# A change to a kernel

A Trainium2 kernel in raw Bass. Each change is traced through the code before it is run; then its result is given, and at the end why.

## The inputs

From the reference program:

~~~python
kernel_name = 'mk_seq_preln_d1_jaxref_r8_f7b0b5'
_drawn_inputs = setup_inputs
def setup_inputs(seed: int=0):
    np.random.seed(seed)
    _w = jnp.asarray
    def _L0_attn_setup():
        import jax, jax.numpy as jnp
        import numpy as np
        import math
        DIM, NHEAD, WINDOW = (128, 16, 128)
        DK = DIM // NHEAD
        key = jax.random.key(seed)
        k1, k2, k3 = jax.random.split(key, 3)
        x = jax.random.normal(k1, (4, 256, DIM), dtype=jnp.float32)
        w_qkv = jax.random.normal(k2, (3 * DIM, DIM), dtype=jnp.float32) * (1.0 / math.sqrt(DIM))
        w_proj = jax.random.normal(k3, (DIM, DIM), dtype=jnp.float32) * (1.0 / math.sqrt(DIM))
        return {'x': x, 'w_qkv': w_qkv, 'w_proj': w_proj}
    _L0_attn_in = _L0_attn_setup()
    def _L0_ffn_setup():
        import jax, jax.numpy as jnp
        import numpy as np
        TOPK = 8
        BN_EPS = 1e-05
        key = jax.random.key(seed)
        ks = jax.random.split(key, 5)
        b, n, d = (2, 128, 128)
        h, nk, kd = (8, 32, 128)
        ne = nk * nk
        scale = 0.02
        return {'inputs': jax.random.normal(ks[0], (b, n, d), jnp.float32), 'gamma': jnp.ones((d,), jnp.float32), 'beta': jnp.zeros((d,), jnp.float32), 'w_q': jax.random.normal(ks[1], (2 * h * kd, d), jnp.float32) * scale, 'keys': jax.random.normal(ks[2], (h, nk, 2, kd), jnp.float32) * scale, 'key_in': jax.random.normal(ks[3], (ne, d), jnp.float32) * scale, 'key_out': jax.random.normal(ks[4], (ne, d), jnp.float32) * scale}
    _L0_ffn_in = _L0_ffn_setup()
    _d = {'L0_attn_x': _L0_attn_in['x'], 'L0_attn_w_qkv': _L0_attn_in['w_qkv'], 'L0_attn_w_proj': _L0_attn_in['w_proj'], 'L0_ffn_gamma': _L0_ffn_in['gamma'], 'L0_ffn_beta': _L0_ffn_in['beta'], 'L0_ffn_w_q': _L0_ffn_in['w_q'], 'L0_ffn_keys': _L0_ffn_in['keys'], 'L0_ffn_key_in': _L0_ffn_in['key_in'], 'L0_ffn_key_out': _L0_ffn_in['key_out']}
    _x0 = _d['L0_attn_x']
    _d['L0_attn_x'] = jax.random.normal(jax.random.fold_in(jax.random.key(seed), 1), (16, 512, 128), dtype=_x0.dtype)
    del _x0
    return _d
def setup_inputs(seed=0):
    import zlib
    import numpy as np
    out = dict(_drawn_inputs(seed))
    spreads = {'L0_ffn_gamma': (1.0, 0.6), 'L0_ffn_beta': (0.0, 0.8)}
    factors = {'L0_ffn_w_q': 8.0, 'L0_ffn_keys': 8.0, 'L0_ffn_key_in': 8.0, 'L0_ffn_key_out': 8.0}
    for name, (base, spread) in spreads.items():
        noise = np.random.default_rng([zlib.crc32(name.encode()), seed]).standard_normal(out[name].shape)
        drawn = base * np.exp(spread * noise) if base else spread * noise
        out[name] = jnp.asarray(drawn.astype(out[name].dtype))
    for name, factor in factors.items():
        out[name] = (out[name] * factor).astype(out[name].dtype)
    return out
~~~

## The kernel

This version passes the check below. Parts that the changes do not touch are left out, as marked.

~~~python
from contextlib import ExitStack
import numpy as np
import concourse.bass as bass
from concourse import mybir
F32 = mybir.dt.float32
BF16 = mybir.dt.bfloat16
ACT = mybir.ActivationFunctionType
ALU = mybir.AluOpType
AX = mybir.AxisListType
P = 128
SEQS = 16
T = 512
TILES = T // P
H = 16
DK = P // H
EPS = 1e-5
TERMS = 9
KQ = TERMS * DK
SHIFT = 3
HT = H // 2 * TILES
TWO_ONES = float(np.array([0x3F803F80], np.uint32).view(np.float32)[0])
SLOT_V = 32
SLOT_PT = 1280
VSLOT = ((6, 1), (10, 1), (14, 1), (2, 2))
ASLOT = (3, 8)
VSUB = TILES * H // 2 * SLOT_V
def attention(nc, ctx, x, w_qkvT, w_projT, identb, band, w_q, keysT, idf, bnst, KM, extra, x1_out, x2T_out, first):
    def sb(name, shape, dt=F32):
        return ctx.enter_context(nc.sbuf_tensor(name, shape, dt))
    def ps(name, shape, dt=F32):
        return ctx.enter_context(nc.psum_tensor(name, shape, dt))
    def sem(name):
        return ctx.enter_context(nc.semaphore(name))
    xs = x.rearrange("(s i p) c -> s p i c", i=TILES, p=P)
    x1s = x1_out.rearrange("(s i p) c -> s p i c", i=TILES, p=P)
    x2Ts = x2T_out.rearrange("c (s n) -> s c n", n=T)
    q_parts = nc.dram_tensor("q_parts", (3, P, T), BF16, kind="Internal").ap()
    k_parts = nc.dram_tensor("k_parts", (3, P, T), BF16, kind="Internal").ap()
    m_parts = nc.dram_tensor("m_parts", (3, H, T), BF16, kind="Internal").ap()
    wq = sb("wq", [P, 3 * P])
    wp = sb("wp", [P, P])
    WQF = sb("WQF", [P, 2 * FH, P])
    KT = sb("KT", [P, 2 * FH * NK])
    idb = sb("idb", [P, P], BF16)
    bandb = sb("bandb", [P, 2 * P], BF16)
    xin = [sb(f"xin{b}", [P, TILES, P]) for b in range(2)]
    xres = sb("xres", [P, TILES, P])
    st6 = sb("st6", [P, TILES, 6])
    mv = sb("mv", [P, TILES, 2])
    ve = sb("ve", [P, TILES])
    half = sb("half", [P, TILES])
    rs = sb("rs", [P, TILES])
    xn = sb("xn", [P, TILES, P])
    xnT = [sb(f"xnT{b}", [P, T]) for b in range(2)]
# ... lines 55 to 58 left out
    Q = [sb(f"Q{b}", [P, H, T], BF16) for b in range(2)]
    K = [sb(f"K{b}", [P, H, T], BF16) for b in range(2)]
    V = [sb(f"V{b}", [P, 2 * VSUB + SLOT_V]) for b in range(2)]
    mx = sb("mx", [P, H, TILES])
    mp = sb("mp", [HT, 3, P], BF16)
    rm = sb("rm", [HT, P])
    PT = sb("PT", [P, 8, SLOT_PT])
    U = [sb(f"U{b}", [P, 2, T]) for b in range(2)]
    rec = sb("rec", [P, 2, 2 * H])
    A = sb("A", [P, TILES, P])
    AT = sb("AT", [P, T])
# ... lines 70 to 76 left out
    SX = ps("SX", [P, 2, 256])
    SY = ps("SY", [P, 2, 512])
    TX = ps("TX", [P, 2, 256])
    TY = ps("TY", [P, 2, 512])
    PV = ps("PV", [P, T])
    MB = ps("MB", [P, TILES, P])
    names = ("waits_passed max_parts_stored memory_loaded keys_merged keys_copied consts_loaded "
             "v_pads_set k_ones_set x_variance x_rstd x_loaded xn_ready xn_turned xnT_ready q_product "
             "q_part1 q_rest q_part2 q_part3 k_product k_part1 k_rest k_part2 k_part3 v_product "
# ... lines 86 to 91 left out
    S = {n: sem("a_" + n) for n in names}
    def steps(eng, do):
        for t in range(-1, SEQS + 2):
            do(t, t)
    SHARED = [(1, "mt1", -1, "max_rest", 2, 2), (3, "att0", -2, "att_normed", 2, 1), (4, "xnT", 1, "xnT_ready", 1, 1),
# ... lines 97 to 99 left out
    ORDER = [n for _, n, *_ in SHARED]
    def bank_free(pe, name, t, c):
        at = ORDER.index(name)
        for back in range(1, len(SHARED) + 1):
            j, dt = (at - back) % len(SHARED), -1 if back > at else 0
            _, _, off, sname, per, nth = SHARED[j]
            if 0 <= c + dt + off < SEQS:
                pe.wait_ge(S[sname], (t + dt + off) * per + nth)
                return
    def await_(eng, semaphore, count):
        eng.wait_ge(semaphore, count)
        eng.sem_inc(S["waits_passed"], 1)
    def v_slots(b):
        x = VSUB + SLOT_V // 2
        return V[b][:, 0:2 * x].rearrange("p (s x) -> p s x", s=2)[:, :, 0:VSUB].rearrange("p s (m w) -> p s m w", w=SLOT_V)
    block = ctx.enter_context(nc.Block())
    @block.sync
    def _(sp):
        sp.dma_start(xin[0][:, :, :], xs[0]).then_inc(S["x_loaded"], 16)
        for dst, src in ((wq[:, :], w_qkvT), (wp[:, :], w_projT), (idb[:, :], identb), (bandb[:, :], band)):
            sp.dma_start(dst, src).then_inc(S["consts_loaded"], 16)
        for dst, src in extra[:1]:
            sp.dma_start(dst, src).then_inc(S["consts_loaded"], 16)
        sp.wait_ge(S["x_loaded"], 16)
        sp.dma_start(xin[1][:, :, :], xs[1]).then_inc(S["x_loaded"], 16)
        sp.wait_ge(S["x_loaded"], 32)
        for dst, src in [(WQF[:, :, :], w_q.rearrange("(g k) d -> k g d", k=P)), (KT[:, :], keysT)] + extra[1:]:
            sp.dma_start(dst, src).then_inc(S["memory_loaded"], 16)
        def back(t, half_, b):
            hs = slice(8 * half_, 8 * half_ + 8)
            to = S["heads_0_7_loaded"] if half_ == 0 else S["heads_8_15_loaded"]
            for a in range(3):
                sp.dma_start(K[b][24 * a:24 * a + 24, hs, :],
                             k_parts.rearrange("a (d h) n -> (a d) h n", h=H)[:, hs, :]).then_inc(to, 16)
                for e in range(3):
                    r = 24 * a + 8 * e
                    sp.dma_start(Q[b][r:r + 8, hs, :],
                                 q_parts[a].rearrange("(d h) n -> d h n", h=H)[:, hs, :]).then_inc(to, 16)
        def shift_rows(t, half_, b):
            hs = slice(8 * half_, 8 * half_ + 8)
            sp.dma_start(m_parts[:, hs, :].rearrange("r h (i n) -> (h i) r n", n=P), mp[:, :, :]).then_inc(S["max_parts_stored"], 16)
            await_(sp, S["max_parts_stored"], 16 * (2 * t + half_ + 1))
            sp.dma_start(Q[b][KQ:KQ + 3, hs, :], m_parts[:, hs, :]).then_inc(S["max_rows_loaded"], 16)
        def step(t, c):
            if 0 <= c - 2 < SEQS:
                if c - 3 >= 0:
                    await_(sp, S["x1_ready"], t - 2)
                sp.dma_start(xres[:, :, :], xs[t - 2]).then_inc(S["residual_loaded"], 16)
            if 0 <= c - 1 < SEQS:
                await_(sp, S["max_part3"], (t - 1) * 2 + 2)
                shift_rows(t - 1, 1, (c - 1) % 2)
            if 0 <= c + 1 < SEQS:
                await_(sp, S["q_part3"], t + 2)
                if c >= 0:
                    await_(sp, S["heads_0_7_loaded"], 16 * 12 * (t + 1))
                    await_(sp, S["heads_8_15_loaded"], 16 * 12 * (t + 1))
                sp.dma_start(q_parts.rearrange("a p n -> p a n"), qp[:, :, :]).then_inc(S["q_stored"], 16)
                await_(sp, S["k_part3"], t + 2)
                sp.dma_start(k_parts.rearrange("a p n -> p a n"), kp[:, :, :]).then_inc(S["k_stored"], 16)
                await_(sp, S["q_stored"], 16 * (t + 2))
                await_(sp, S["k_stored"], 16 * (t + 2))
                if c - 1 >= 0:
                    await_(sp, S["inner_scoresT"], (t - 1) * H + 8)
                if c >= 0 and c + 2 < SEQS:
                    sp.dma_start(xin[c % 2][:, :, :], xs[t + 2]).then_inc(S["x_loaded"], 16)
                if c <= 0:
                    sp.wait_ge(S["k_ones_set"], c + 2)
                back(t + 1, 0, (c + 1) % 2)
            if 0 <= c < SEQS:
                await_(sp, S["max_part3"], t * 2 + 1)
                shift_rows(t, 0, c % 2)
            if 0 <= c - 2 < SEQS:
                if c == SEQS + 1:
                    x1_first, x2T_first = first
                    sp.wait_ge(S["x1_stored"], 16)
                    sp.dma_start(x1_first[:, :, :], x1s[0]).then_inc(S["first_loaded"], 16)
                    sp.wait_ge(S["x2T_stored"], 16)
                    sp.dma_start(x2T_first[:, :], x2Ts[0]).then_inc(S["first_loaded"], 16)
                await_(sp, S["x1_ready"], t - 1)
                sp.dma_start(x1s[t - 2], X1[:, :, :]).then_inc(S["x1_stored"], 16)
                await_(sp, S["x2T_ready"], t - 1)
                sp.dma_start(x2Ts[t - 2], X2T[:, :]).then_inc(S["x2T_stored"], 16)
            if 0 <= c + 1 < SEQS:
                if c - 1 >= 0:
                    await_(sp, S["inner_scoresT"], (t - 1) * H + 16)
                back(t + 1, 1, (c + 1) % 2)
# ... lines 186 to 190 left out
    def _(pool):
        nc.gpsimd.memset(half[:, :], -0.5).then_inc(S["v_pads_set"], 1)
        for b in range(2):
            nc.gpsimd.memset(V[b][:, :], 0.0).then_inc(S["v_pads_set"], 1)
        pool.wait_ge(S["v_pads_set"], 3)
        for b in range(2):
            nc.gpsimd.memset(v_slots(b)[:, :, :, DK:DK + 1], 1.0).then_inc(S["v_pads_set"], 1)
        def mask(out, pairs, stop_low):
            s = 1 if stop_low else -1
            return nc.gpsimd.affine_select(out=out, in_=out, compare_op=ALU.is_ge, fill=0.0, base=0,
                                           pattern=([[0, 2]] if pairs else []) + [[s, P]], channel_multiplier=-s)
        def step(t, c):
            for h in range(H):
                if h == 1 and 0 <= c + 1 < SEQS:
                    pool.wait_ge(S["x_variance"], t + 2)
                    nc.gpsimd.tensor_tensor(rs[:, :], ve[:, :], half[:, :], ALU.pow).then_inc(S["x_rstd"], 1)
                if 0 <= c - 1 < SEQS:
                    pt = PT[:, h % 8, :]
                    y = pt[:, 512:1280].rearrange("p (j n) -> p j n", j=2)
                    await_(pool, S["outer_exp"], (t - 1) * H + h + 1)
                    mask(pt[:, 128:256], False, False).then_inc(S["exp_masked"], 1)
                    mask(pt[:, 256:384], False, True).then_inc(S["exp_masked"], 1)
                    await_(pool, S["inner_exp"], (t - 1) * H + h + 1)
                    mask(y[:, :, 0:128], True, True).then_inc(S["exp_masked"], 1)
                    mask(y[:, :, 256:384], True, False).then_inc(S["exp_masked"], 1)
                if h == 13 and 0 <= c - 2 < SEQS:
                    pool.wait_ge(S["x1_variance"], t - 1)
                    nc.gpsimd.tensor_tensor(trs[:, :], te[:, :], half[:, :], ALU.pow).then_inc(S["x1_rstd"], 1)
        steps(pool, step)
    @block.scalar
    def _(act):
        act.wait_ge(S["v_pads_set"], 5)
        def step(t, c):
            b = c % 2
            for h in range(H):
                if h == 1 and 0 <= c - 1 < SEQS:
                    shift(t - 1, 2)
                if h == 9 and 0 <= c < SEQS:
                    shift(t, 1)
                if h == 4 and 0 <= c + 1 < SEQS:
                    act.wait_ge(S["xn_turned"], t + 2)
                    if c - 1 >= 0:
                        act.wait_ge(S["v_product"], t)
                    nc.scalar.copy(xnT[1 - b][:, :].rearrange("p (i n) -> p i n", n=P), MB[:, :, :]).then_inc(S["xnT_ready"], 1)
                for hh, nm, src, dst, r, sc in ((5, "q", MB, qp, rq, DK ** -0.5), (7, "k", MB, kp, rk, 1.0)):
                    if h == hh and 0 <= c + 1 < SEQS:
                        act.wait_ge(S[nm + "_product"], t + 2)
                        if c >= 0:
                            act.wait_ge(S[nm + "_stored"], 16 * (t + 1))
                        nc.scalar.mul(dst[:, 0, :].rearrange("p (i n) -> p i n", n=P), src[:, :, :], sc).then_inc(S[nm + "_part1"], 1)
                    if h == hh + 1 and 0 <= c + 1 < SEQS:
                        act.wait_ge(S[nm + "_rest"], t + 2)
                        nc.scalar.copy(dst[:, 1, :], r[:, :]).then_inc(S[nm + "_part2"], 1)
                if h == 8 and c == -1:
                    act.wait_ge(S["keys_merged"], 1)
                    nc.scalar.copy(KM[:, :], MB[:, :, :].rearrange("p i n -> p (i n)")).then_inc(S["keys_copied"], 1)
                if h == 13 and 0 <= c < SEQS:
                    act.wait_ge(S["v_product"], t + 1)
                    if c >= 2:
                        act.wait_ge(S["values_product"], (t - 1) * 4)
                    nc.scalar.copy(v_slots(b)[:, :, :, 0:DK], MB[:, :, :].rearrange("p (s i) (m d) -> p s (i m) d", s=2, d=DK)).then_inc(S["v_ready"], 1)
                for g, (sl, ds_) in enumerate(VSLOT):
                    if g % 2 and h == sl and 0 <= c - ds_ < SEQS:
                        act.wait_ge(S["values_product"], (t - ds_) * 4 + g + 1)
                        if c - ds_ >= 2:
                            act.wait_ge(S["att_turned"], (t - ds_ - 1) * 2)
                        nc.scalar.copy(U[(c - ds_) % 2][:, g // 2, :], PV[:, :]).then_inc(S["values_copied"], 1)
                if h == 11 and 0 <= c - 2 < SEQS:
                    act.wait_ge(S["attT_product"], t - 1)
                    nc.scalar.copy(AT[:, :].rearrange("p (i n) -> p i n", n=P), MB[:, :, :]).then_inc(S["attT_copied"], 1)
                if h == 15 and 0 <= c - 2 < SEQS:
                    act.wait_ge(S["x2_turned"], t - 1)
                    if c - 2 >= 1:
                        act.wait_ge(S["x2T_stored"], 16 * (t - 2))
                        act.wait_ge(S["bn_stats_ready"], t - 2)
                    nc.scalar.copy(X2T[:, :].rearrange("p (i n) -> p i n", n=P), MB[:, :, :]).then_inc(S["x2T_ready"], 1)
                if 0 <= c - 1 < SEQS:
                    pt = PT[:, h % 8, :]
                    n = (t - 1) * H + h + 1
                    act.wait_ge(S["outer_scoresT"], n)
                    if h >= 8:
                        act.wait_ge(S["values_product"], (t - 1) * 4 + (h - 8) // 4 + 1)
                    elif c - 1 >= 1:
                        act.wait_ge(S["values_product"], (t - 2) * 4 + 2 + h // 4 + 1)
                    nc.scalar.activation(pt[:, 0:512], TX[:, :, :].rearrange("p j n -> p (j n)"), ACT.Exp).then_inc(S["outer_exp"], 1)
                    act.wait_ge(S["inner_scoresT"], n)
                    nc.scalar.activation(pt[:, 512:1280].rearrange("p (j n) -> p j n", j=2), TY[:, :, 0:384], ACT.Exp).then_inc(S["inner_exp"], 1)
        def shift(s, nth):
            act.wait_ge(S["maxima_turned"], s * 2 + nth)
            prev = (s * 2 + nth - 1)
            if not isinstance(prev, int) or prev >= 1:
                act.wait_ge(S["max_rows_loaded"], prev * 16)
            nc.scalar.mul(mp[:, 0, :], MB[0:HT, 0, :], -1.0).then_inc(S["max_part1"], 1)
            act.wait_ge(S["max_rest"], s * 2 + nth)
            nc.scalar.copy(mp[:, 1, :], rm[:, :]).then_inc(S["max_part2"], 1)
        steps(act, step)
    @block.vector
    def _(dve):
        def stats(part, s, src, a6, av, ae, s1, s2, to):
            if part == 0:
                for i in range(TILES):
                    nc.vector.bn_stats(a6[:, i, :], src[:, i, :]).then_inc(s1, 1)
                return
            await_(dve, s1, (s + 1) * TILES)
            for i in range(TILES):
                nc.vector.bn_aggr(av[:, i, :], a6[:, i, :]).then_inc(s2, 1)
            dve.wait_ge(s2, (s + 1) * TILES)
            nc.vector.tensor_scalar(ae[:, :], av[:, :, 1], EPS, None, ALU.add).then_inc(to, 1)
        def norm(src, av, r, dst, to):
            for i in range(TILES):
                o = nc.vector.tensor_scalar(dst[:, i, :], src[:, i, :], av[:, i, 0:1], r[:, i:i + 1], ALU.subtract, ALU.mult)
            o.then_inc(to, 1)
        def shift(s, nth):
            dve.wait_ge(S["max_part1"], s * 2 + nth)
            nc.vector.scalar_tensor_tensor(out=rm[:, :], in0=MB[0:HT, 0, :], scalar=-1.0, in1=mp[:, 0, :],
                                           op0=ALU.mult, op1=ALU.subtract).then_inc(S["max_rest"], 1)
            dve.wait_ge(S["max_part2"], s * 2 + nth)
            nc.vector.tensor_tensor(mp[:, 2, :], rm[:, :], mp[:, 1, :], ALU.subtract).then_inc(S["max_part3"], 1)
        def step(t, c):
            b = c % 2
            for h in range(H):
                if 0 <= c < SEQS:
                    n = t * H + h + 1
                    dve.wait_ge(S["outer_scores"], n)
                    if h == 0 and c >= 1:
                        dve.wait_ge(S["maxima_turned"], t * 2 - 1)
                    if h == 8 and c >= 1:
                        dve.wait_ge(S["maxima_turned"], t * 2)
                    nc.vector.tensor_reduce(mx[:, h, 0:4:3], SX[:, :, :], AX.X, ALU.max).then_inc(S["outer_maxima"], 1)
                    dve.wait_ge(S["inner_scores"], n)
                    nc.vector.tensor_reduce(mx[:, h, 1:3], SY[:, :, 0:384], AX.X, ALU.max).then_inc(S["inner_maxima"], 1)
                if h == 1 and 0 <= c - 1 < SEQS:
                    shift(t - 1, 2)
                if h == 9 and 0 <= c < SEQS:
                    shift(t, 1)
                if h == 0 and 0 <= c + 1 < SEQS:
                    dve.wait_ge(S["x_loaded"], 16 * (t + 2))
                    stats(0, t + 1, xin[1 - b], st6, mv, ve, S["x_stats"], S["x_means"], S["x_variance"])
                if h == 1 and 0 <= c + 1 < SEQS:
                    stats(1, t + 1, xin[1 - b], st6, mv, ve, S["x_stats"], S["x_means"], S["x_variance"])
# ... lines 331 to 338 left out
                for hh, nm, dst, r, sc in ((5, "q", qp, rq, DK ** -0.5), (7, "k", kp, rk, 1.0)):
# ... lines 340 to 344 left out
                    if h == hh + 1 and 0 <= c + 1 < SEQS:
                        dve.wait_ge(S[nm + "_part2"], t + 2)
                        nc.vector.tensor_tensor(dst[:, 2, :], r[:, :], dst[:, 1, :], ALU.subtract).then_inc(S[nm + "_part3"], 1)
                for i, sl in enumerate(ASLOT):
                    if h == sl and 0 <= c - 2 < SEQS:
# ... lines 350 to 356 left out
                if h == 12 and 0 <= c - 2 < SEQS:
                    dve.wait_ge(S["projected"], t - 1)
                    dve.wait_ge(S["residual_loaded"], 16 * (t - 1))
                    if c - 2 >= 1:
                        dve.wait_ge(S["x1_stored"], 16 * (t - 2))
                    nc.vector.tensor_tensor(X1[:, :, :], MB[:, :, :], xres[:, :, :], ALU.add).then_inc(S["x1_ready"], 1)
                if h == 13 and 0 <= c - 2 < SEQS:
                    dve.wait_ge(S["x1_ready"], t - 1)
                    stats(0, t - 2, X1, t6, tv, te, S["x1_stats"], S["x1_means"], S["x1_variance"])
                    stats(1, t - 2, X1, t6, tv, te, S["x1_stats"], S["x1_means"], S["x1_variance"])
                if h == 14 and 0 <= c - 2 < SEQS:
                    dve.wait_ge(S["x1_rstd"], t - 1)
                    norm(X1, tv, trs, X2, S["x2_ready"])
            if 0 <= c - 2 < SEQS:
                dve.wait_ge(S["x2T_ready"], t - 1)
                nc.vector.bn_stats(bnst[:, t - 2, :] if isinstance(t, int) else bnst[:, bass.ds(t - 2, 1), :].rearrange("p o n -> p (o n)"), X2T[:, :]).then_inc(S["bn_stats_ready"], 1)
        steps(dve, step)
    @block.tensor
    def _(pe):
        pe.wait_ge(S["consts_loaded"], 80)
        pe.wait_ge(S["v_pads_set"], 5)
        HI, LO = bandb[:, 0:P], bandb[:, P:2 * P]
        def scores(t, c, h):
            b, n = c % 2, t * H + h + 1
            if h == 0:
                pe.wait_ge(S["heads_0_7_loaded"], 192 * (t + 1))
            if h == 8:
                pe.wait_ge(S["heads_8_15_loaded"], 192 * (t + 1))
            def tile(out, i, k0, k1, clear=True):
                pe.matmul(out, Q[b][0:KQ, h, i * P:(i + 1) * P], K[b][0:KQ, h, k0 * P:k1 * P],
                          start=clear, stop=False, skip_group_check=True)
            def outside(out, band_):
                return pe.matmul(out, idb[:, :], band_, start=False, stop=True, skip_group_check=True)
            if c > 0 or h > 0:
                pe.wait_ge(S["outer_maxima"], n - 1)
            tile(SX[:, 0, :], 0, 0, 2)
            tile(SX[:, 1, :], 3, 2, 4, False)
            outside(SX[:, :, :].rearrange("p j n -> p (j n)")[:, P:3 * P], bandb[:, :]).then_inc(S["outer_scores"], 1)
            if c > 0 or h > 0:
                pe.wait_ge(S["inner_maxima"], n - 1)
            for n, i in enumerate((1, 2)):
                tile(SY[:, n, 0:3 * P], i, i - 1, i + 2)
                outside(SY[:, n, 0:P], LO)
                o = outside(SY[:, n, 2 * P:3 * P], HI)
            o.then_inc(S["inner_scores"], 1)
        def scoresT(t, c, h):
            s = t - 1
            b, n = (c - 1) % 2, s * H + h + 1
            R = KQ + SHIFT
            if h == 0:
                pe.wait_ge(S["max_rows_loaded"], 32 * s + 16)
            if h == 8:
                pe.wait_ge(S["max_rows_loaded"], 32 * s + 32)
            def tile(out, j, q0, q1):
                return pe.matmul(out[:, 0:(q1 - q0) * P], K[b][0:R, h, j * P:(j + 1) * P], Q[b][0:R, h, q0 * P:q1 * P],
                                 start=True, stop=True, skip_group_check=True)
            if c > 1 or h > 0:
                pe.wait_ge(S["outer_exp"], n - 1)
            tile(TX[:, 0, :], 0, 0, 2)
            tile(TX[:, 1, :], 3, 2, 4).then_inc(S["outer_scoresT"], 1)
            if c > 1 or h > 0:
                pe.wait_ge(S["inner_exp"], n - 1)
            tile(TY[:, 0, :], 1, 0, 3)
            tile(TY[:, 1, :], 2, 1, 4).then_inc(S["inner_scoresT"], 1)
        SPAN = [(0, 0, 2), (512, 0, 3), (896, 1, 4), (256, 2, 4)]
        def values(s, c, g):
# ... lines 423 to 428 left out
            for j, (at, q0, q1) in enumerate(SPAN):
                for e in range(4):
                    h, slot = 4 * g + e, g % 2 * VSUB + (j * 8 + g // 2 * 4 + e) * SLOT_V
                    o = pe.matmul(PV[32 * e:32 * e + 32, q0 * P:q1 * P], V[b][:, slot:slot + SLOT_V],
                                  PT[:, h % 8, at:at + (q1 - q0) * P], start=(j == 0 and g % 2 == 0), stop=(j == 3 and g % 2 == 1),
                                  skip_group_check=True)
            o.then_inc(S["values_product"], 1)
        def step(t, c):
            b = c % 2
            for h in range(H):
                if 0 <= c < SEQS:
                    scores(t, c, h)
                if h == 1 and 0 <= c - 1 < SEQS:
                    bank_free(pe, "mt1", t, c)
                    pe.wait_ge(S["inner_maxima"], t * H)
                    pe.transpose(MB[0:HT, 0, :], mx[:, 8:16, :].rearrange("p h i -> p (h i)"), idf[:, :]).then_inc(S["maxima_turned"], 1)
                if h == 9 and 0 <= c < SEQS:
                    bank_free(pe, "mt0", t, c)
                    pe.wait_ge(S["inner_maxima"], t * H + 8)
                    pe.transpose(MB[0:HT, 0, :], mx[:, 0:8, :].rearrange("p h i -> p (h i)"), idf[:, :]).then_inc(S["maxima_turned"], 1)
                if h == 4 and 0 <= c + 1 < SEQS:
                    bank_free(pe, "xnT", t, c)
                    pe.wait_ge(S["xn_ready"], t + 2)
                    for i in range(TILES):
                        o = pe.transpose(MB[:, i, :], xn[:, i, :], idf[:, :])
                    o.then_inc(S["xn_turned"], 1)
                if h == 5 and 0 <= c + 1 < SEQS:
                    bank_free(pe, "q", t, c)
                    pe.wait_ge(S["xnT_ready"], t + 2)
                    pe.matmul(MB[:, :, :], wq[:, 0:P], xnT[1 - b][:, :], start=True, stop=True).then_inc(S["q_product"], 1)
                if h == 7 and 0 <= c + 1 < SEQS:
                    bank_free(pe, "k", t, c)
                    pe.matmul(MB[:, :, :], wq[:, P:2 * P], xnT[1 - b][:, :], start=True, stop=True).then_inc(S["k_product"], 1)
                if h == 8 and c == -1:
                    pe.wait_ge(S["memory_loaded"], 16 * (2 + len(extra) - 1))
                    pe.wait_ge(S["k_rest"], 1)
                    mb = MB[:, :, :].rearrange("p i n -> p (i n)")
# ... lines 466 to 505 left out
GROUPS = 16
GT = 4
GN = GT * P
FH = 8
NK = 32
NE = NK * NK
BLK = NE // P
TOPK = 8
CAND = 20
RING = 16
WRING = 8
EVEN_PARTS = ((), (), (), (), ((1, 0), (1, 1), (1, 2), (1, 3), (1, 4), (1, 5), (2, 0), (2, 1)), (), ((1, 6),), ((1, 7),))
ODD_PARTS = ((), (), ((1, 2),), ((1, 3),), ((1, 4), (1, 5)), (), ((1, 6),), ((1, 7),))
SIM0 = 2
SLOT_A, SLOT_OUT, SLOT_SIM, SLOT_B = 0, 2, 4, 6
COPY_B, COPY_A, COPY_OUT, COPY_SIM = 1, 3, 5, 7
def ffn(nc, ctx, x1, x2T, KM, key_in, key_out, gb, ident, bnst, first, out):
    def sb(name, shape, dt=F32):
        return ctx.enter_context(nc.sbuf_tensor(name, shape, dt))
    def ps(name, shape, dt=F32):
        return ctx.enter_context(nc.psum_tensor(name, shape, dt))
    def sem(name):
        return ctx.enter_context(nc.semaphore(name))
# ... lines 529 to 538 left out
    BNT = [sb(f"BNT{b}", [P, GN]) for b in range(2)]
    GE = [sb(f"GE{b}", [P, BLK, GN]) for b in range(2)]
    OUT = [sb(f"OUT{b}", [P, GT, P]) for b in range(2)]
    SIM = [sb(f"SIM{b}", [P, 2, FH, NK]) for b in range(4)]
    M8Y = [sb(f"M8Y{b}", [P, FH, TOPK]) for b in range(2)]
    CD = sb("CD", [P, FH, CAND])
    D8 = sb("D8", [P, FH, TOPK])
    E8 = sb("E8", [P, FH, TOPK])
    Z = sb("Z", [P, FH])
    LZ = sb("LZ", [P, FH])
    NB = [sb(f"NB{b}", [P, FH]) for b in range(2)]
    SUM = [sb(f"SUM{b}", [P, NE]) for b in range(RING)]
    W = [sb(f"W{b}", [P, NE]) for b in range(WRING)]
    CT = [sb(f"CT{b}", [P, BLK, P]) for b in range(2)]
    E = [ps(f"E{b}", [P, NE]) for b in range(2)]
    WT = ps("WT", [P, BLK, P])
    MB = ps("MB2", [P, GN])
    SMALL = ps("SMALL", [P, 4, FH, TOPK])
    M8X = [SMALL[:, b, :, :] for b in range(2)]
    TOP = [SMALL[:, 2 + b, :, :] for b in range(2)]
# ... lines 559 to 562 left out
    S = {n: sem("f_" + n) for n in names}
    def steps(eng, do):
        for g in range(GROUPS):
            do(g, g % 2, g < GROUPS - 1)
    def wait_pos(eng, s, v):
        if not isinstance(v, int) or v > 0:
            eng.wait_ge(s, v)
    def await_(eng, semaphore, count):
        eng.wait_ge(semaphore, count)
        eng.sem_inc(S["waits_passed"], 1)
    block = ctx.enter_context(nc.Block())
    @block.sync
    def _(sp):
        sp.sem_inc(S["x2T_loaded"], 16)
        sp.sem_inc(S["x1_loaded"], 16)
        def group(g, b, more):
            real = not (isinstance(g, int) and g == 0)
            if more:
                await_(sp, S["x2T_loaded"], (g + 1) * 16)
                if real:
                    await_(sp, S["bn_rows"], g)
                    await_(sp, S["expert_copied"], g * BLK)
                sp.dma_start(X2T[1 - b][:, :], x2Tg[g + 1]).then_inc(S["x2T_loaded"], 16)
            if real:
                store(g - 1, 1 - b)
            if more:
                await_(sp, S["x1_loaded"], (g + 1) * 16)
                sp.dma_start(X1[1 - b][:, :, :], x1g[g + 1]).then_inc(S["x1_loaded"], 16)
        def store(g, b):
            await_(sp, S["out_copied"], (g + 1) * GT)
            sp.dma_start(outg[g], OUT[b][:, :, :]).then_inc(S["out_stored"], 16)
            await_(sp, S["out_stored"], (g + 1) * 16)
        steps(sp, group)
        store(GROUPS - 1, 1)
    def pair_sums(eng, j, h, q):
        sx = SIM[q][:, 0, h, :].unsqueeze(2).broadcast_to([P, NK, NK])
        sy = SIM[q][:, 1, h, :].unsqueeze(1).broadcast_to([P, NK, NK])
        return eng.tensor_tensor(SUM[(q * FH + h) % RING][:, :].rearrange("p (i j) -> p i j", i=NK), sx, sy, ALU.add)
    def sum_buffer_free(eng, j, h):
        wait_pos(eng, S["weights_masked"], j * FH + h - RING + 1)
    @block.gpsimd
    def _(pool):
        nc.gpsimd.memset(hb[:, :], -0.5).then_inc(S["half_set"], 1)
        pool.wait_ge(S["half_set"], 1)
        pool.wait_ge(S["bn_variance"], 1)
        nc.gpsimd.tensor_tensor(rb[:, :], vb[:, :], hb[:, :], ALU.pow).then_inc(S["bn_rstd"], 1)
        def group(g, b, more):
            for k in range(GT):
                j = g * GT + k
                pool.wait_ge(S["sim_copied"], j + 1)
                for h in range(FH):
                    sum_buffer_free(pool, j, h)
                    pair_sums(nc.gpsimd, j, h, k).then_inc(S["pair_sums"], 1)
        steps(pool, group)
    @block.scalar
    def _(act):
        def sim_copy(j, q):
            act.wait_ge(S["sim_product"], j + 1)
            nc.scalar.copy(SIM[q][:, :, :, :].rearrange("p a h k -> p (a h k)"), MB[:, :]).then_inc(S["sim_copied"], 1)
        def gelus(g, b, half):
            act.wait_ge(S["expert_copied"], g * BLK + (half + 1) * 4)
            o = GE[b][:, 4 * half:4 * half + 4, :].rearrange("p e n -> p (e n)")
            nc.scalar.activation(o, o, ACT.Gelu).then_inc(S["gelu_ready"], 1)
            nc.scalar.preload_act_table_set("natural_log_exp_and_others")
        def o_copy(g, b, e):
            act.wait_ge(S["expert_product"], g * BLK + e + 1)
            nc.scalar.copy(GE[b][:, e, :], MB[:, :]).then_inc(S["expert_copied"], 1)
        def bnt(g, b):
            act.wait_ge(S["x2T_loaded"], (g + 1) * 16)
            nc.scalar.activation(BNT[b][:, :], X2T[b][:, :], ACT.Identity, scale=ab[:, 0:1], bias=ab[:, 1:2]).then_inc(S["bn_rows"], 1)
        def finish(j, g, b, k):
            act.wait_ge(S["out_product"], j + 1)
            wait_pos(act, S["out_stored"], (g - 1) * 16)
            nc.scalar.copy(OUT[b][:, k, :], MB[:, 0:P]).then_inc(S["out_copied"], 1)
# ... lines 637 to 647 left out
        def small_exp(j):
            act.wait_ge(S["top_less_max"], j + 1)
            nc.scalar.activation(E8[:, :, :].rearrange("p h k -> p (h k)"), D8[:, :, :].rearrange("p h k -> p (h k)"), ACT.Exp).then_inc(S["top_exp"], 1)
        def small_ln(j):
            act.wait_ge(S["exp_sum"], j + 1)
            nc.scalar.activation(LZ[:, :], Z[:, :], ACT.Ln).then_inc(S["log_sum"], 1)
# ... lines 654 to 692 left out
    def _(dve):
        nc.vector.bn_aggr(mvb[:, :], bnst[:, :, :].rearrange("p s n -> p (s n)")).then_inc(S["bn_mean"], 1)
        dve.wait_ge(S["bn_mean"], 1)
        nc.vector.tensor_scalar(vb[:, :], mvb[:, 1:2], EPS, None, ALU.add).then_inc(S["bn_variance"], 1)
        dve.wait_ge(S["bn_rstd"], 1)
        nc.vector.tensor_tensor(ab[:, 0:1], rb[:, :], gb[:, 0:1], ALU.mult).then_inc(S["bn_coef"], 1)
        dve.wait_ge(S["bn_coef"], 1)
        nc.vector.tensor_tensor(mvb[:, 1:2], mvb[:, 0:1], ab[:, 0:1], ALU.mult).then_inc(S["bn_coef"], 1)
        dve.wait_ge(S["bn_coef"], 2)
        nc.vector.tensor_tensor(ab[:, 1:2], gb[:, 1:2], mvb[:, 1:2], ALU.subtract).then_inc(S["bn_coef"], 1)
        dve.wait_ge(S["bn_coef"], 3)
        def choose(part, j, r, q):
# ... lines 705 to 712 left out
            if part == 4:
# ... lines 714 to 717 left out
                nc.vector.tensor_tensor(CD[:, :, 12:16].rearrange("p h (a b) -> p h a b", a=2),
                                        x[:, :, 2:4].unsqueeze(3).broadcast_to([P, FH, 2, 2]),
                                        y[:, :, 0:2].unsqueeze(2).broadcast_to([P, FH, 2, 2]), ALU.add)
                nc.vector.tensor_tensor(CD[:, :, 16:20], x[:, :, 4:8], y[:, :, 0:1].broadcast_to([P, FH, 4]), ALU.add).then_inc(S["candidates"], 1)
            if part == 5:
                await_(dve, S["candidates"], j + 1)
# ... lines 724 to 728 left out
            if part == 6:
                dve.wait_ge(S["top_exp"], j + 1)
                nc.vector.tensor_reduce(Z[:, :], E8[:, :, :], AX.X, ALU.add).then_inc(S["exp_sum"], 1)
            if part == 7:
                dve.wait_ge(S["log_sum"], j + 1)
                nc.vector.scalar_tensor_tensor(out=NB[q][:, :], in0=LZ[:, :], scalar=-1.0, in1=TOP[q][:, :, 0], op0=ALU.mult, op1=ALU.subtract).then_inc(S["bias_ready"], 1)
        dve.wait_ge(S["x2T_loaded"], 16)
        nc.vector.tensor_scalar(BNT[0][:, :], X2T[0][:, :], ab[:, 0:1], ab[:, 1:2], ALU.mult, ALU.add).then_inc(S["bn_rows"], 1)
        for part in range(8):
            choose(part, 0, 0, 0)
        def experts(j, g, b, k):
            dve.wait_ge(S["weights_turned"], (j + 1) * FH)
            dve.wait_ge(S["gelu_ready"], (g + 1) * 2)
            wait_pos(dve, S["out_product"], j - 1)
            nc.vector.tensor_tensor(CT[k % 2][:, :, :], WT[:, :, :], GE[b][:, :, k * P:(k + 1) * P], ALU.mult).then_inc(S["experts_weighted"], 1)
# ... lines 744 to 762 left out
    def _(pe):
        def similar(j, b, k):
            pe.matmul(MB[:, :], BNT[b][:, k * P:(k + 1) * P], KM[:, :], start=True, stop=True).then_inc(S["sim_product"], 1)
        def o_block(b, e):
            pe.matmul(MB[:, :], key_in[:, e * P:(e + 1) * P], X2T[b][:, :], start=True, stop=True).then_inc(S["expert_product"], 1)
        for e in range(BLK):
            if e == SIM0:
                pe.wait_ge(S["bn_rows"], 1)
                similar(0, 0, 0)
            pe.wait_ge(S["x2T_loaded"], 16)
            if e >= 4:
                pe.wait_ge(S["expert_copied"], e - 3)
            pe.matmul(E[e // 2 % 2][:, e % 2 * GN:(e % 2 + 1) * GN], key_in[:, e * P:(e + 1) * P], X2T[0][:, :],
                      start=True, stop=True).then_inc(S["expert_product"], 1)
        for k in (1, 2):
            pe.wait_ge(S["sim_copied"], k)
            similar(k, 0, k)
        def outputs(j, g, b, k):
            po = MB[:, 0:P]
            pe.wait_ge(S["x1_loaded"], (g + 1) * 16)
            pe.matmul(po, ident[:, :], X1[b][:, k, :], start=True, stop=False)
            pe.wait_ge(S["experts_weighted"], j + 1)
            for e in range(BLK):
                o = pe.matmul(po, CT[k % 2][:, e, :], key_out[:, e, :], start=False, stop=(e == BLK - 1))
            o.then_inc(S["out_product"], 1)
        def group(g, b, more):
            for k in range(GT):
                j = g * GT + k
                real = not (isinstance(j, int) and j == 0)
                for h in range(FH):
                    if h == SLOT_A and more:
                        pe.wait_ge(S["x2T_loaded"], (g + 2) * 16)
                        pe.wait_ge(S["sim_copied"], j + 3)
                        pe.wait_ge(S["expert_copied"], (g + 1) * BLK + 2 * k)
                        o_block(1 - b, 2 * k)
                    if h == SLOT_OUT and real:
                        pe.wait_ge(S["sim_copied"], j + 3 if more or k < 2 else GROUPS * GT)
                        pe.wait_ge(S["expert_copied"], (g + 1) * BLK + (2 * k + 1 if more else 0))
                        wait_pos(pe, S["out_copied"], j - 1)
                        outputs(j - 1, *((g, b, k - 1) if k else (g - 1, 1 - b, GT - 1)))
                    if h == SLOT_SIM and (more or k < 1):
                        pe.wait_ge(S["bn_rows"], (g + 1) if k < 1 else (g + 2))
                        pe.wait_ge(S["expert_copied"], (g + 1) * BLK + (2 * k + 1 if more else 0))
                        wait_pos(pe, S["out_copied"], j)
                        similar(j + 3, b if k < 1 else 1 - b, (k + 3) % GT)
                    if h == SLOT_B and more:
                        pe.wait_ge(S["sim_copied"], j + 4)
                        o_block(1 - b, 2 * k + 1)
                    pe.wait_ge(S["weights_masked"], j * FH + h + 1)
                    if h == 0:
                        wait_pos(pe, S["experts_weighted"], j)
                    for e in range(BLK):
                        o = pe.matmul(WT[:, e, :], W[h % WRING][:, e * P:(e + 1) * P], ident[:, :], is_transpose=True,
                                      start=(h == 0 and e % 4 == 0), stop=(h == FH - 1), skip_group_check=True)
                    o.then_inc(S["weights_turned"], 1)
        steps(pe, group)
        pe.wait_ge(S["out_copied"], GROUPS * GT - 1)
        outputs(GROUPS * GT - 1, GROUPS - 1, 1, GT - 1)
def program(nc, x, w_qkvT, w_projT, ident, identb, band, w_q, keysT, key_inT, key_out, gb, out):
    x1 = nc.dram_tensor("x1", (SEQS * T, P), F32, kind="Internal").ap()
    x2T = nc.dram_tensor("x2T", (P, SEQS * T), F32, kind="Internal").ap()
    with ExitStack() as both:
        def sb(name, shape):
            return both.enter_context(nc.sbuf_tensor(name, shape, F32))
        idf = sb("idf", [P, P])
        KI = sb("KI", [P, NE])
        KO = sb("KO", [P, BLK, P])
        KM = sb("KM", [P, 2 * FH * NK])
        GB = sb("GB", [P, 2])
        bnst = sb("bnst", [P, SEQS, 6])
        first = [sb("X1_first", [P, TILES, P]), sb("X2T_first", [P, T])]
        extra = [(idf[:, :], ident), (KI[:, :], key_inT), (KO[:, :, :], key_out), (GB[:, :], gb)]
        with ExitStack() as ctx:
            attention(nc, ctx, x, w_qkvT, w_projT, identb, band, w_q, keysT, idf, bnst, KM, extra, x1, x2T, first)
        with ExitStack() as ctx:
            ffn(nc, ctx, x1, x2T, KM, KI, KO, GB, idf, bnst, first, out)
def kernel(L0_attn_x, L0_attn_w_qkv, L0_attn_w_proj, L0_ffn_gamma, L0_ffn_beta, L0_ffn_w_q, L0_ffn_keys,
           L0_ffn_key_in, L0_ffn_key_out):
    import ml_dtypes
    import numpy as np
    import concourse.bacc as bacc
    from concourse.bass_utils import run_bass_kernel_spmd
    w = np.asarray(L0_attn_w_qkv).reshape(3, P, P)
    dh = [w[n].reshape(H, DK, P).transpose(1, 0, 2).reshape(P, P) for n in range(2)]
    by_sub = np.arange(P).reshape(2, 2, 4, DK).transpose(1, 0, 2, 3).reshape(P)
    by_tile = np.arange(P).reshape(2, 2, 4, DK).transpose(0, 2, 1, 3).reshape(P)
    keep = np.arange(P)[None, :] >= np.arange(P)[:, None]
    arrays = {
        "x": np.asarray(L0_attn_x).reshape(SEQS * T, P),
        "w_qkvT": np.concatenate([dh[0].T, dh[1].T, w[2].T[:, by_sub]], axis=1),
        "w_projT": np.asarray(L0_attn_w_proj).T[by_tile],
        "ident": np.eye(P, dtype=np.float32),
        "identb": np.eye(P, dtype=np.float32).astype(ml_dtypes.bfloat16),
        "band": np.concatenate([np.where(keep.T, 0, -1e30), np.where(keep, 0, -1e30)], axis=1).astype(ml_dtypes.bfloat16),
        "w_q": np.asarray(L0_ffn_w_q),
        "keysT": np.asarray(L0_ffn_keys).transpose(3, 2, 0, 1).reshape(P, 2 * FH * NK),
        "key_inT": np.asarray(L0_ffn_key_in).T,
        "key_out": np.asarray(L0_ffn_key_out).reshape(BLK, P, P).transpose(1, 0, 2),
        "gb": np.stack([np.asarray(L0_ffn_gamma), np.asarray(L0_ffn_beta)], axis=1),
    }
    arrays = {name: np.ascontiguousarray(a) for name, a in arrays.items()}
    nc = bacc.Bacc("TRN2", target_bir_lowering=False, num_devices=1)
    args = {name: nc.dram_tensor("in_" + name, a.shape, mybir.dt.from_np(a.dtype), kind="ExternalInput").ap()
            for name, a in arrays.items()}
    out = nc.dram_tensor("out_0", (SEQS * T, P), F32, kind="ExternalOutput").ap()
    program(nc, out=out, **args)
    ran = run_bass_kernel_spmd(nc, [{"in_" + name: a for name, a in arrays.items()}], core_ids=[0])
    return ran.results[0]["out_0"].reshape(SEQS, T, P)
~~~

## The check

Each version is built for the chip and then run in the instruction-level simulator with its race detector on. The run must end, and the outputs must be finite and agree with the reference within bounds. A version can fail by a data race, a semaphore race, a deadlock, NaN or inf, wrong values, a read of memory that it has not written, or a refusal by the build. The simulator fills memory that was never written with NaN and refuses most reads of bytes that still belong to an earlier tile.

## Change 1, to the kernel above

~~~diff
--- before.py
+++ after.py
@@ -24,7 +24,7 @@
 VSLOT = ((6, 1), (10, 1), (14, 1), (2, 2))
 ASLOT = (3, 8)
 VSUB = TILES * H // 2 * SLOT_V
-def attention(nc, ctx, x, w_qkvT, w_projT, identb, band, w_q, keysT, idf, bnst, KM, extra, x1_out, x2T_out, first):
+def attention(nc, ctx, x, w_qkvT, w_projT, bands, w_q, keysT, idf, bnst, KM, extra, x1_out, x2T_out, first):
     def sb(name, shape, dt=F32):
         return ctx.enter_context(nc.sbuf_tensor(name, shape, dt))
     def ps(name, shape, dt=F32):
@@ -41,8 +41,7 @@
     wp = sb("wp", [P, P])
     WQF = sb("WQF", [P, 2 * FH, P])
     KT = sb("KT", [P, 2 * FH * NK])
-    idb = sb("idb", [P, P], BF16)
-    bandb = sb("bandb", [P, 2 * P], BF16)
+    bandf = sb("bandf", [P, 3 * P])
     xin = [sb(f"xin{b}", [P, TILES, P]) for b in range(2)]
     xres = sb("xres", [P, TILES, P])
     st6 = sb("st6", [P, TILES, 6])
@@ -116,7 +115,7 @@
     @block.sync
     def _(sp):
         sp.dma_start(xin[0][:, :, :], xs[0]).then_inc(S["x_loaded"], 16)
-        for dst, src in ((wq[:, :], w_qkvT), (wp[:, :], w_projT), (idb[:, :], identb), (bandb[:, :], band)):
+        for dst, src in ((wq[:, :], w_qkvT), (wp[:, :], w_projT), (bandf[:, :], bands)):
             sp.dma_start(dst, src).then_inc(S["consts_loaded"], 16)
         for dst, src in extra[:1]:
             sp.dma_start(dst, src).then_inc(S["consts_loaded"], 16)
@@ -306,6 +305,10 @@
                                            op0=ALU.mult, op1=ALU.subtract).then_inc(S["max_rest"], 1)
             dve.wait_ge(S["max_part2"], s * 2 + nth)
             nc.vector.tensor_tensor(mp[:, 2, :], rm[:, :], mp[:, 1, :], ALU.subtract).then_inc(S["max_part3"], 1)
+        def masked_max(scores, k0, k1, out):
+            return nc.vector.tensor_tensor_reduce(out=scores, in0=scores, in1=bandf[:, k0 * P:k1 * P], scale=1.0,
+                                                  scalar=-3e38, op0=ALU.add, op1=ALU.max, accum_out=out)
+        dve.wait_ge(S["consts_loaded"], 64)
         def step(t, c):
             b = c % 2
             for h in range(H):
@@ -316,9 +319,12 @@
                         dve.wait_ge(S["maxima_turned"], t * 2 - 1)
                     if h == 8 and c >= 1:
                         dve.wait_ge(S["maxima_turned"], t * 2)
-                    nc.vector.tensor_reduce(mx[:, h, 0:4:3], SX[:, :, :], AX.X, ALU.max).then_inc(S["outer_maxima"], 1)
-                    dve.wait_ge(S["inner_scores"], n)
-                    nc.vector.tensor_reduce(mx[:, h, 1:3], SY[:, :, 0:384], AX.X, ALU.max).then_inc(S["inner_maxima"], 1)
+                    masked_max(SX[:, 0, :], 1, 3, mx[:, h, 0:1])
+                    masked_max(SX[:, 1, :], 0, 2, mx[:, h, 3:4]).then_inc(S["outer_maxima"], 1)
+                    dve.wait_ge(S["inner_scores"], 2 * n - 1)
+                    masked_max(SY[:, 0, 0:3 * P], 0, 3, mx[:, h, 1:2]).then_inc(S["inner_maxima"], 1)
+                    dve.wait_ge(S["inner_scores"], 2 * n)
+                    masked_max(SY[:, 1, 0:3 * P], 0, 3, mx[:, h, 2:3]).then_inc(S["inner_maxima"], 1)
                 if h == 1 and 0 <= c - 1 < SEQS:
                     shift(t - 1, 2)
                 if h == 9 and 0 <= c < SEQS:
@@ -373,32 +379,25 @@
         steps(dve, step)
     @block.tensor
     def _(pe):
-        pe.wait_ge(S["consts_loaded"], 80)
+        pe.wait_ge(S["consts_loaded"], 64)
         pe.wait_ge(S["v_pads_set"], 5)
-        HI, LO = bandb[:, 0:P], bandb[:, P:2 * P]
         def scores(t, c, h):
             b, n = c % 2, t * H + h + 1
             if h == 0:
                 pe.wait_ge(S["heads_0_7_loaded"], 192 * (t + 1))
             if h == 8:
                 pe.wait_ge(S["heads_8_15_loaded"], 192 * (t + 1))
-            def tile(out, i, k0, k1, clear=True):
-                pe.matmul(out, Q[b][0:KQ, h, i * P:(i + 1) * P], K[b][0:KQ, h, k0 * P:k1 * P],
-                          start=clear, stop=False, skip_group_check=True)
-            def outside(out, band_):
-                return pe.matmul(out, idb[:, :], band_, start=False, stop=True, skip_group_check=True)
+            def tile(out, i, k0, k1):
+                return pe.matmul(out, Q[b][0:KQ, h, i * P:(i + 1) * P], K[b][0:KQ, h, k0 * P:k1 * P],
+                                 start=True, stop=True, skip_group_check=True)
             if c > 0 or h > 0:
                 pe.wait_ge(S["outer_maxima"], n - 1)
             tile(SX[:, 0, :], 0, 0, 2)
-            tile(SX[:, 1, :], 3, 2, 4, False)
-            outside(SX[:, :, :].rearrange("p j n -> p (j n)")[:, P:3 * P], bandb[:, :]).then_inc(S["outer_scores"], 1)
-            if c > 0 or h > 0:
-                pe.wait_ge(S["inner_maxima"], n - 1)
-            for n, i in enumerate((1, 2)):
-                tile(SY[:, n, 0:3 * P], i, i - 1, i + 2)
-                outside(SY[:, n, 0:P], LO)
-                o = outside(SY[:, n, 2 * P:3 * P], HI)
-            o.then_inc(S["inner_scores"], 1)
+            tile(SX[:, 1, :], 3, 2, 4).then_inc(S["outer_scores"], 1)
+            for e, i in enumerate((1, 2)):
+                if c > 0 or h > 0:
+                    pe.wait_ge(S["inner_maxima"], 2 * n - 3 + e)
+                tile(SY[:, e, 0:3 * P], i, i - 1, i + 2).then_inc(S["inner_scores"], 1)
         def scoresT(t, c, h):
             s = t - 1
             b, n = (c - 1) % 2, s * H + h + 1
@@ -440,11 +439,11 @@
                     scores(t, c, h)
                 if h == 1 and 0 <= c - 1 < SEQS:
                     bank_free(pe, "mt1", t, c)
-                    pe.wait_ge(S["inner_maxima"], t * H)
+                    pe.wait_ge(S["inner_maxima"], t * H * 2)
                     pe.transpose(MB[0:HT, 0, :], mx[:, 8:16, :].rearrange("p h i -> p (h i)"), idf[:, :]).then_inc(S["maxima_turned"], 1)
                 if h == 9 and 0 <= c < SEQS:
                     bank_free(pe, "mt0", t, c)
-                    pe.wait_ge(S["inner_maxima"], t * H + 8)
+                    pe.wait_ge(S["inner_maxima"], t * H * 2 + 16)
                     pe.transpose(MB[0:HT, 0, :], mx[:, 0:8, :].rearrange("p h i -> p (h i)"), idf[:, :]).then_inc(S["maxima_turned"], 1)
                 if h == 4 and 0 <= c + 1 < SEQS:
                     bank_free(pe, "xnT", t, c)
@@ -818,7 +817,7 @@
         steps(pe, group)
         pe.wait_ge(S["out_copied"], GROUPS * GT - 1)
         outputs(GROUPS * GT - 1, GROUPS - 1, 1, GT - 1)
-def program(nc, x, w_qkvT, w_projT, ident, identb, band, w_q, keysT, key_inT, key_out, gb, out):
+def program(nc, x, w_qkvT, w_projT, ident, bands, w_q, keysT, key_inT, key_out, gb, out):
     x1 = nc.dram_tensor("x1", (SEQS * T, P), F32, kind="Internal").ap()
     x2T = nc.dram_tensor("x2T", (P, SEQS * T), F32, kind="Internal").ap()
     with ExitStack() as both:
@@ -833,12 +832,11 @@
         first = [sb("X1_first", [P, TILES, P]), sb("X2T_first", [P, T])]
         extra = [(idf[:, :], ident), (KI[:, :], key_inT), (KO[:, :, :], key_out), (GB[:, :], gb)]
         with ExitStack() as ctx:
-            attention(nc, ctx, x, w_qkvT, w_projT, identb, band, w_q, keysT, idf, bnst, KM, extra, x1, x2T, first)
+            attention(nc, ctx, x, w_qkvT, w_projT, bands, w_q, keysT, idf, bnst, KM, extra, x1, x2T, first)
         with ExitStack() as ctx:
             ffn(nc, ctx, x1, x2T, KM, KI, KO, GB, idf, bnst, first, out)
 def kernel(L0_attn_x, L0_attn_w_qkv, L0_attn_w_proj, L0_ffn_gamma, L0_ffn_beta, L0_ffn_w_q, L0_ffn_keys,
            L0_ffn_key_in, L0_ffn_key_out):
-    import ml_dtypes
     import numpy as np
     import concourse.bacc as bacc
     from concourse.bass_utils import run_bass_kernel_spmd
@@ -852,8 +850,7 @@
         "w_qkvT": np.concatenate([dh[0].T, dh[1].T, w[2].T[:, by_sub]], axis=1),
         "w_projT": np.asarray(L0_attn_w_proj).T[by_tile],
         "ident": np.eye(P, dtype=np.float32),
-        "identb": np.eye(P, dtype=np.float32).astype(ml_dtypes.bfloat16),
-        "band": np.concatenate([np.where(keep.T, 0, -1e30), np.where(keep, 0, -1e30)], axis=1).astype(ml_dtypes.bfloat16),
+        "bands": np.concatenate([np.where(keep, 0, -1e30), np.zeros((P, P)), np.where(keep.T, 0, -1e30)], axis=1).astype(np.float32),
         "w_q": np.asarray(L0_ffn_w_q),
         "keysT": np.asarray(L0_ffn_keys).transpose(3, 2, 0, 1).reshape(P, 2 * FH * NK),
         "key_inT": np.asarray(L0_ffn_key_in).T,
~~~

### Trace

**Step 1. The hunks, in order.**
- `attention` takes `bands` instead of `identb, band`.
- SBUF `idb` [128,128] BF16 and `bandb` [128,256] BF16 go. `bandf` [128,384] F32 comes.
- SP: the constant loads are now `wq`, `wp`, `bandf`, on `consts_loaded`.
- DVE: new `masked_max`, a `tensor_tensor_reduce` that rewrites PSUM `SX`/`SY` and puts a maximum into `mx`. A wait `consts_loaded` 64 is added.
- DVE: two `tensor_reduce` become four `masked_max`. `inner_maxima` now rises twice per head.
- PE: the initial wait goes from 80 to 64. `outside` is gone, `tile` has `start=True, stop=True`, and `inner_scores` rises twice per head.
- PE: the waits before the two `mx` transposes are doubled.
- `program`, the call and the host arrays: `bands` replaces two arrays, and the `ml_dtypes` import goes.

**Step 2. Do the names and constants reach their readers?** The host keys are x, w_qkvT, w_projT, ident, bands, w_q, keysT, key_inT, key_out and gb. Those are `program`'s parameters beside `out`. `bands` is [128,384], cast by `.astype(np.float32)`, and matches `bandf`. Both printed uses of `ml_dtypes` are deleted. SP issues three loads plus `extra[:1]` (`idf`), and 4 × 16 = 64. DVE waits for that full total before its first use of `bandf`, and PE does so before `wq` and `idf`. With all four DMAs required, a partial count of one cannot stand in for another. SP issues them with no wait in front, so the new DVE wait cannot form a cycle. `memory_loaded` still counts `2 + len(extra) - 1`.

**Step 3. Is there room?** The change is 1536 − 256 − 512 = +768 bytes per partition in attention. The large printed buffers are Q and K 65536, PT 40960, V 16640, WQF 8192 and U 8192. With the remaining printed ones the total stays well below 208 KiB. Growth is small, and the total cannot be formed exactly because some declarations are left out.

**Step 4. Does the mask land on the same columns?** `keep[p,n]` is n ≥ p. Before, `HI` was `keep.T` and `LO` was `keep`. The flattened `SX[P:3P]` received HI on the second block of `SX[:,0]` and LO on the first block of `SX[:,1]`. Now `bands` is [keep, 0, keep.T] = [LO, 0, HI].
- `SX[:,0]` with blocks 1:3 gets [0, HI], as before.
- `SX[:,1]` with 0:2 gets [LO, 0], as before.
- Each `SY` row with 0:3 gets [LO, 0, HI]: LO on 0:P and HI on 2P:3P, as before.

Row mapping: SX row 0 is tile 0 to `mx[..0]`, SX row 1 is tile 3 to `mx[..3]`, and SY rows 0 and 1 are tiles 1 and 2 to `mx[..1]` and `mx[..2]`. The old slices `0:4:3` and `1:3` gave the same. The mask values are near −1e30, above the seed −3e38, and a score plus −1e30 stays finite. Every row has unmasked keys, so its maximum is the true one; scale 1.0 changes nothing.

**Step 5. Are the operands legal?** in0 is PSUM F32 and in1 is SBUF F32, so only one tensor input comes from PSUM. The output to PSUM is F32, which the Trainium skill's PSUM page allows for VectorE. The shapes are [128,256] with [128,256] and [128,384] with [128,384]; `mx[:, h, 0:1]` is [128,1]. Each output is exactly its own input, element for element, with no shifted overlap, and PSUM excludes the two-port modes. Max is an ordinary reduction, and no low-precision sum appears.

**Step 6. PSUM written bits.** `SX` is one 2048-byte bank. Tile 0 with `start=True` writes columns 0..255. Tile 3, also `start=True`, clears the bank's bits and overwrites 256..511. The skill's PSUM page says that bits, not data, are cleared, so tile 0's numbers remain. Nothing accumulates afterwards, since `outside` is gone. DVE's in-place write leaves the bits alone, and the next head starts with `start=True` again, so no old masked value is added. `SY` spans two banks, one row each, each written by one starting matmul. The bits do no harm here.

**Step 7. SX handshake.** Head n: PE waits `outer_maxima` n−1, writes two tiles and increments `outer_scores` on the second. DVE waits n and runs two `masked_max`; the increment is on the second. Could the first still be reading or writing SX, or writing `mx[..0]`, when the count rises? The first one carries no increment. The skill calls VectorE strict FIFO and describes its next op as starting after the pipe empties. `norm` also signals four independent writes with its last one. The two ops share no data, so no same-engine read-after-write arises. PE's two matmuls complete in program order by the skill's TensorE page, so one increment covers both.

**Step 8. SY handshake by numbers.** DVE on head n waits `inner_scores` 2n−1, then 2n, and raises `inner_maxima` to 2n−1, then 2n. PE waits 2n−3+e.
- n=1 (c=0, h=0): no wait. PE writes row 0 (scores=1) and row 1 (scores=2). DVE takes them at 1 and 2.
- n=2: row 0 waits 1, when head 1's row 0 is reduced; row 1 waits 2, when row 1 is reduced.
- n=129: row 0 waits 255, row 1 waits 256, which are head 128's two increments.
- n=256: the waits are 509 and 510. DVE ends at 512.

Can PE write row 0 while DVE works on row 1? Yes, but those are separate banks. The loop variable is now `e`, so `n` keeps its value in the wait expression; the former shadowing by `n` would have broken this arithmetic, and it is removed. Every increment of each semaphore comes from one engine in order.

**Step 9. Readers of mx.** mt0 at t waits 32t+16: heads 0..7 contribute 16 beyond the 32 per earlier sequence. At t=0 that is 16. mt1 at t waits 32t: 32 at t=1, 512 at t=16, exactly the final total. Outer maxima precede inner ones on DVE, so columns 0 and 3 are complete too. Overwriting: DVE's waits on `maxima_turned` at h=0 and h=8 still stand before all four writes. A left-out line naming these semaphores cannot be judged; the printed `SHARED` entries use other ones.

**Step 10. Can the finer counts deadlock?** PE at head h+1 row 1 needs DVE's head h row 1, which needs only PE's earlier head h matmul. mt0 at PE h=9 comes after `scores` for h=9, and needs DVE only through h=7. DVE's h=8 wait is for mt1 of the previous sequence, issued at PE h=1. No dependency points forward.

**Step 11. Weighing.** No fault emerges from the printed lines. The riskiest new access is DVE's in-place write of SX and SY beside PE's next scores. It is closed by `pe.wait_ge(S["outer_maxima"], n - 1)` and `pe.wait_ge(S["inner_maxima"], 2 * n - 3 + e)`. What remains uncertain is the builder's and simulator's handling of `tensor_tensor_reduce` with add and max, and left-out uses of the removed names. The forecast is a pass.

Verdict before the run: it passes the check (chance of passing: 84 in 100).

### Result

The version passed the check. It also gave the right result on a Trainium2 chip.

## Why change 1 passed

A near version failed with a data race:

~~~text
RaceCondition: Single-core race (core 0)
WRITE(masked) without proper synchronization with prior op WRITE(masked) which is DVE instruction #20, but this WRITE is only synchronized with DVE instructions through #19.
Prior Instruction I-5109 : DVE TENSOR_TENSOR_REDUCE_ADD_MAX wait:S[a_outer_scores]>=1 out=[dt.float32@masked_set:[[384, 128], [1, 256]], dt.float32@mx_set:[[64, 128], [1, 1]]] in=[dt.float32@SX_set:[[512, 128], [1, 256]], dt.float32@bandf_set+128:[[384, 128], [1, 256]], -300000000000000000000000000000000000000, 1] isa_opcode=174 verify=True op_name=TENSOR_TENSOR_REDUCE_ADD_MAX rd1_en=True subdim=0 shape=CustomDveShape.TTSS imm2=0.0 row=1 perf_max=0 stateful=False 
[cut]
~~~

From that version to this one:

~~~diff
--- before.py
+++ after.py
@@ -43,5 +43,4 @@
     KT = sb("KT", [P, 2 * FH * NK])
     bandf = sb("bandf", [P, 3 * P])
-    masked = sb("masked", [P, 3 * P])
     xin = [sb(f"xin{b}", [P, TILES, P]) for b in range(2)]
     xres = sb("xres", [P, TILES, P])
@@ -308,5 +307,5 @@
             nc.vector.tensor_tensor(mp[:, 2, :], rm[:, :], mp[:, 1, :], ALU.subtract).then_inc(S["max_part3"], 1)
         def masked_max(scores, k0, k1, out):
-            return nc.vector.tensor_tensor_reduce(out=masked[:, 0:(k1 - k0) * P], in0=scores, in1=bandf[:, k0 * P:k1 * P], scale=1.0,
+            return nc.vector.tensor_tensor_reduce(out=scores, in0=scores, in1=bandf[:, k0 * P:k1 * P], scale=1.0,
                                                   scalar=-3e38, op0=ALU.add, op1=ALU.max, accum_out=out)
         dve.wait_ge(S["consts_loaded"], 64)
~~~

The easiest place to break is between two neighbouring `masked_max` calls. Each is a VectorE instruction that writes a full-width tensor as well as one column of `mx`, and no wait stands between the two on `SX`.

The near version sent that tensor to one scratch, `out=masked[:, 0:(k1 - k0) * P]`. The message names I-5109, the first SX reduction: `wait:S[a_outer_scores]>=1`, output `masked_set` 256 wide. It carries no `then_inc`. The later write was synchronised only "through #19", while I-5109 is #20. The message does not print that writer; likely it is the next call, on `SX[:, 1, :]`. The checker's rule, from the message, is that queue order alone does not order two writes of the same bytes by VectorE.

With `out=scores`, the pair writes `SX[:, 0, :]` and `SX[:, 1, :]`, and the SY pair writes separate rows. The same bytes are written again only after PE has passed `pe.wait_ge(S["outer_maxima"], n - 1)` or `pe.wait_ge(S["inner_maxima"], 2 * n - 3 + e)`, and VectorE has then waited on the new `outer_scores` or `inner_scores`. The dumped tensor is never used, since the next head's `start=True` matmuls overwrite it.

The trace in hindsight. The forecast was right. Step 7 decided it ("The two ops share no data"), with step 8 for the recount of `inner_maxima`.

Step 10 is false in "which needs only PE's earlier head h matmul": at h = 8 with c ≥ 1, VectorE first waits `maxima_turned` ≥ 2t. That is met by the transpose PE issued at h = 1, so no cycle arises there. At h = 0 with c ≥ 1 it waits `maxima_turned` ≥ 2t − 1, met by the transpose at h = 9 of the previous step. VectorE's queue also holds other waits between heads, such as `max_part1` in `shift`, which the step did not list.

Step 7 leaned on the pipe emptying, though the skill's VectorE page adds that an op that is not held starts earlier; disjoint outputs carry the step between the two VectorE ops, and strict FIFO carries it for the one increment that covers both.

Step 3's total and step 9's readers partly rested on left-out lines. The result settles the doubt about `tensor_tensor_reduce` with add and max in place on PSUM, and the fit in SBUF.

To carry over. When a reduction is replaced by an instruction that also writes a full-width tensor, trace that tensor's bytes between neighbouring calls on the same engine: a shared scratch needs a wait or an explicit drain between its writers, while disjoint regions rewritten only through a semaphore handshake do not.
